# A change to a kernel

A Trainium2 kernel in raw Bass. Each change is traced through the code before it is run; then its result is given, and at the end why.

## The inputs

From the reference program:

~~~python
kernel_name = 'mk_xattn_seq_d2_seqx_r8_6b010e'
~~~

The reference program's inputs, by name, type and shape:

~~~text
x: float32 [64, 128, 160]
ctx_768: float32 [64, 77, 96]
L0_xattn_n1_g: float32 [160]
L0_xattn_n1_b: float32 [160]
L0_xattn_q1: float32 [160, 160]
L0_xattn_k1: float32 [160, 160]
L0_xattn_v1: float32 [160, 160]
L0_xattn_o1_w: float32 [160, 160]
L0_xattn_o1_b: float32 [160]
L0_xattn_n2_g: float32 [160]
L0_xattn_n2_b: float32 [160]
L0_xattn_q2: float32 [160, 160]
L0_xattn_k2: float32 [96, 160]
L0_xattn_v2: float32 [96, 160]
L0_xattn_o2_w: float32 [160, 160]
L0_xattn_o2_b: float32 [160]
L0_xattn_n3_g: float32 [160]
L0_xattn_n3_b: float32 [160]
L0_xattn_ff_w1: float32 [160, 1280]
L0_xattn_ff_b1: float32 [1280]
L0_xattn_ff_w2: float32 [640, 160]
L0_xattn_ff_b2: float32 [160]
L1_xattn_g1: float32 [160]
L1_xattn_be1: float32 [160]
L1_xattn_wq1: float32 [160, 1280]
L1_xattn_wk1: float32 [160, 1280]
L1_xattn_wv1: float32 [160, 1280]
L1_xattn_wo1: float32 [1280, 160]
L1_xattn_bo1: float32 [160]
L1_xattn_g2: float32 [160]
L1_xattn_be2: float32 [160]
L1_xattn_wq2: float32 [160, 1280]
L1_xattn_wk2: float32 [96, 1280]
L1_xattn_wv2: float32 [96, 1280]
L1_xattn_wo2: float32 [1280, 160]
L1_xattn_bo2: float32 [160]
L1_xattn_g3: float32 [160]
L1_xattn_be3: float32 [160]
L1_xattn_w_ff1: float32 [160, 1280]
L1_xattn_b_ff1: float32 [1280]
L1_xattn_w_ff2: float32 [640, 160]
L1_xattn_b_ff2: float32 [160]
~~~

## The kernel

This version passes the check below. Parts that the changes do not touch are left out, as marked.

~~~python
import numpy as np
import concourse.bass as bass
from concourse import mybir
from contextlib import ExitStack
F32 = mybir.dt.float32
F32R = mybir.dt.float32r
ALU = mybir.AluOpType
ACT = mybir.ActivationFunctionType
AX = mybir.AxisListType
P = 128
SEQS, TOK, D = 64, 128, 160
CTX_TOK, CTX_D = 77, 96
HEADS = 20
FF = 640
MAIN = 128
REM = D - MAIN
STACK = 3 * REM
GROUP = 4
GROUPS = HEADS // GROUP
PAIR = 2
PSTEPS = PAIR * GROUPS
QSTEPS = 2 * PSTEPS
PAIRS = SEQS // PAIR
# ... lines 24 to 29 stand in the diff
    return not isinstance(count, int) or count > 0
def address(engine, value):
    return value if isinstance(value, int) else engine.snap(value)
def clear(nc, semaphores):
    with nc.Block() as block:
        @block.sync
        def _(sp):
            for semaphore in semaphores:
                sp.sem_clear(semaphore)
class Machine:
    def __init__(self, nc):
        self.nc, self.stage_semaphores = nc, []
    def semaphore(self, ctx, name):
        self.stage_semaphores.append(ctx.enter_context(self.nc.semaphore(name)))
# ... lines 44 to 47 left out
class Norm:
    def __init__(self, m, ctx, tag, bank, done_reading):
        nc = m.nc
        sb = lambda name, shape, dt=F32: ctx.enter_context(nc.sbuf_tensor(f"{tag}_{name}", shape, dt))
        sem = lambda name: m.semaphore(ctx, f"{tag}_{name}")
# ... lines 53 to 68 left out
        self.s_biased = sem("x_biased")
# ... lines 70 to 106 left out
    def gpsimd_bias(self, e, n, seq):
        nc, m = self.m.nc, self.m
        if due(n + 1):
            e.wait_ge(self.s_h, n + 1)
        nc.gpsimd.tensor_tensor(m.xpair(seq), m.xpair(seq), m.out_bias[:].unsqueeze(1).broadcast_to([P, PAIR, D]),
                                ALU.add).then_inc(self.s_biased, 1)
    def tensor_transpose(self, e, n):
# ... lines 114 to 121 left out
        for part in range(2):
            for a in range(PAIR):
                last = nc.tensor.transpose(self.bank[:, part * PAIR * P + a * P: part * PAIR * P + (a + 1) * P],
                                           self.h[:, a, part * P:(part + 1) * P], self.m.ident[:])
        last.then_inc(self.s_hT, 1)
    def scalar_affine(self, e, n, par, parts_used):
# ... lines 128 to 132 left out
        for part in range(2):
            nc.scalar.activation(self.y[:, part, :], self.bank[:, part * PAIR * P:(part + 1) * PAIR * P], ACT.Identity,
                                 bias=m.norm_cols[:, 2 * part + 1:2 * part + 2],
                                 scale=m.norm_cols[:, 2 * part:2 * part + 1]).then_inc(self.s_y, 1)
# ... lines 137 to 141 left out
        nc.scalar.copy(self.high[par][:], self.y[:, 0, :]).then_inc(self.s_high, 1)
        nc.scalar.copy(self.yhigh[:], self.y[:, 1, :]).then_inc(self.s_high, 1)
    def vector_split(self, e, n, par):
        nc, m = self.m.nc, self.m
        if due(n * 2 + 2):
            e.wait_ge(self.s_high, n * 2 + 2)
# ... lines 148 to 154 stand in the diff
        sem = lambda name: m.semaphore(ctx, f"{tag}_{name}")
        WIDE = 1280
        plain = [[sb(f"plain{i}{part}", [P, WIDE]) for part in range(2)] for i in range(len(jobs))]
        scaled = [sb(f"scaled{part}", [P, WIDE]) for part in range(2)]
        rem_high = sb("rem_high", [P, WIDE], F32R)
        s_load = [sem(f"load{i}") for i in range(len(jobs))]
        s_extra = sem("extra")
        s_x = sem("x_in")
        s_scaled = sem("scaled")
# ... lines 164 to 170 stand in the diff
        for i, (src, parts, cols, scale, thrice) in enumerate(jobs):
            for part in range(2 if src.shape[0] == D else 1):
                units.append((i, part, STACK if part else min(MAIN, src.shape[0]), thrice or scale != 1.0))
        @block.sync
        def _(sp):
            for i, (src, parts, cols, scale, thrice) in enumerate(jobs):
                rows = min(MAIN, src.shape[0])
                sp.dma_start(plain[i][0][0:rows, 0:cols], src[0:rows, :]).then_inc(s_load[i], 16)
                if src.shape[0] == D:
                    for c in range(3):
                        sp.dma_start(plain[i][1][c * REM:(c + 1) * REM, 0:cols], src[MAIN:D, :]).then_inc(s_load[i], 16)
            for dst, src in x_loads:
# ... lines 183 to 196 stand in the diff
            laid = rems = 0
            for u, (i, part, rows, first) in enumerate(units):
                src, (high, low, stack), cols, scale, thrice = jobs[i]
                wide = GROUPS * P if thrice else cols
                w = (scaled[part] if first else plain[i][part])[0:rows, 0:wide]
                laid += first
                if first:
                    act.wait_ge(s_scaled, laid)
                else:
                    act.wait_ge(s_load[i], 16 * (4 if src.shape[0] == D else 1))
                if part and rems:
                    act.wait_ge(s_rest, u - 1)
                rems += part
                nc.scalar.copy((rem_high if part else high)[0:rows, 0:wide], w).then_inc(s_high, 1)
            act.wait_ge(s_extra, 16 * len(extra_loads))
        @block.vector
        def _(dve):
            zeros = 0
            for u, (i, part, rows, first) in enumerate(units):
                src, (high, low, stack), cols, scale, thrice = jobs[i]
                wide = GROUPS * P if thrice else cols
                w = plain[i][part][0:rows, 0:cols]
                dve.wait_ge(s_load[i], 16 * (4 if src.shape[0] == D else 1))
                if first and u >= 2:
                    dve.wait_ge(s_rest, u - 1)
                if thrice:
                    t, dh = scaled[part][0:rows, 0:wide], cols // HEADS
                    nc.vector.memset(t, 0.0).then_inc(s_zero, 1)
                    zeros += 1
                    dve.wait_ge(s_zero, zeros)
                    nc.vector.tensor_scalar(
                        t.rearrange("p (h c) -> p h c", h=HEADS)[:, :, 0:3 * dh].rearrange("p h (c d) -> p h c d", c=3),
                        w.rearrange("p (h d) -> p h d", h=HEADS).unsqueeze(2).broadcast_to([rows, HEADS, 3, dh]),
                        scale, None, ALU.mult).then_inc(s_scaled, 1)
                    w = t
                elif first:
                    nc.vector.tensor_scalar(scaled[part][0:rows, 0:wide], w, scale, None, ALU.mult).then_inc(s_scaled, 1)
                    w = scaled[part][0:rows, 0:wide]
                dve.wait_ge(s_high, u + 1)
                if part:
                    nc.vector.scalar_tensor_tensor(
                        out=stack[0:rows, 0:wide], in0=rem_high[0:rows, 0:wide].bitcast(F32),
                        scalar=m.minus_last_row[0:rows, 0:1], in1=w, op0=ALU.mult, op1=ALU.add).then_inc(s_rest, 1)
                else:
                    nc.vector.tensor_tensor(low[0:rows, 0:wide], w, high[0:rows, 0:wide].bitcast(F32),
                                            ALU.subtract).then_inc(s_rest, 1)
def products(nc, out, pairs):
    for i, (stationary, moving) in enumerate(pairs):
        last = nc.tensor.matmul(out, stationary, moving, start=(i == 0), stop=(i == len(pairs) - 1))
    return last
def norm_loads(m, g, b, out_bias):
    loads = []
    for c, v in ((0, g), (1, b)):
        col = v.rearrange("(n a) -> n a", a=1)
# ... lines 251 to 254 left out
def attention(m, tag, dh, cross, g, b, wq, wk, wv, wo, bo, context, x_loads=()):
    nc = m.nc
    small = dh < 32
    NK = CTX_TOK if cross else TOK
    TILES = GROUPS if small else HEADS * dh // P
# ... lines 260 to 277 stand in the diff
        bank = lambda name: ctx.enter_context(nc.psum_tensor(f"{tag}_{name}_bank", [P, 512], F32))
        packed = small or cross
        scores_banks = ctx.enter_context(nc.psum_tensor(f"{tag}_scores_banks", [P, 2, 512], F32))
        SCORES_LAG = 1 if packed else 0
        def head_scores(k, j):
# ... lines 283 to 288 stand in the diff
        if small:
            qstack = [sb(f"qstack{i}", [P, TILES, PAIR * P], F32R) for i in range(2)]
            kstack = sb("kstack", [P, TILES, PAIR * NK], F32R)
            kblocks = [sb(f"kblocks{i}", [P, TILES, PAIR, GROUP * NK], F32R) for i in range(2)]
# ... lines 293 to 307 stand in the diff
            ctx_low = [sb(f"ctx_low{i}", [P, PAIR * NK], F32R) for i in range(2)]
        s_ctx = [sem(f"ctx_in{i}") for i in range(2)]
        s_ctxT = sem("ctxT")
        s_scores = sem("scores")
        s_negmax = sem("negmax_ready")
        s_exp = sem("exp")
        s_rsums = sem("rsums_ready")
        s_probs = sem("probs_ready")
# ... lines 316 to 321 stand in the diff
        s_qkproj = sem("qkproj")
        s_qkhigh = sem("qkhigh")
        s_qk = sem("qk_ready")
        s_kblocks = [sem(f"kblocks{i}_ready") for i in range(2)]
# ... lines 326 to 332 stand in the diff
        number = lambda q, k: q * QSTEPS + k
        pair_of = lambda q, k: q * 2 + k // PSTEPS
        seq_of = lambda q, k: q * 4 + k // GROUPS
        def tile_at(q, k):
            s = k % PSTEPS
            if not live(pair_of(q, k) + 1, PAIRS):
                return None
            return s, (k // PSTEPS + 1) % 2, (pair_of(q, k) + 1) * PSTEPS + s
        def chunk_at(q, k):
            s = k % PSTEPS
# ... lines 343 to 361 stand in the diff
            def step(q, k):
                n, ahead = number(q, k), pair_of(q, k) + 2
                if cross and k % PSTEPS == 0 and live(ahead, PAIRS):
                    par = (k // PSTEPS) % 2
                    source = context(address(sp, q * 4 + 2 * (k // PSTEPS) + 4))
                    if due(ahead - 1):
                        sp.wait_ge(s_ctxT, ahead - 1)
                    sp.dma_start(ctx_in[par][0:NK, :, :], source).then_inc(s_ctx[par], 16)
                if small and k % PSTEPS == GROUPS and live(ahead - 1, PAIRS):
                    par = (k // PSTEPS + 1) % 2
                    if isinstance(n, int) and n < 0:
                        sp.wait_ge(s_zero, len(zeroed))
                    if due((ahead - 1) * PSTEPS + GROUPS):
                        sp.wait_ge(s_qk, (ahead - 1) * PSTEPS + GROUPS)
                    for j in range(GROUP):
                        rows = slice(32 * j, 32 * j + 32)
                        sp.dma_start(kblocks[par][rows, :, :, j * NK:(j + 1) * NK].bitcast(F32),
                                     kstack[rows, :, :].bitcast(F32).rearrange("p t (a k) -> p t a k", a=PAIR)).then_inc(s_kblocks[par], 16)
            run(sp, step)
        @block.gpsimd
# ... lines 382 to 394 stand in the diff
                    nc.gpsimd.tensor_tensor(probs[i][:], probs[i][:], rsums[i][:].unsqueeze(2).broadcast_to([P, GROUP, NK]),
                                            ALU.mult).then_inc(s_probs, 1)
            run(pool, step)
        @block.scalar
        def _(act):
            def step(q, k):
                n, s, ahead = number(q, k), k % PSTEPS, pair_of(q, k) + 2
                tile = tile_at(q, k)
                if tile and small:
# ... lines 404 to 409 left out
                    nc.scalar.copy(qk_high[t % 2][:, 0:width], qk_bank[:, 0:width]).then_inc(s_qkhigh, 1)
                if live(n, STEPS):
                    i = k % 4
                    if due(n + 1):
                        act.wait_ge(s_negmax, n + 1)
# ... lines 415 to 422 stand in the diff
                    if due(r + 1):
                        act.wait_ge(s_qkproj, r + 1)
                    if due(n):
                        act.wait_ge(s_scores, n)
                    if cross:
                        if isinstance(n, int) and n < 0:
                            act.wait_ge(s_zero, len(zeroed))
                        nc.scalar.copy(qk[par][:, t, 0:PAIR * P], qk_bank[:, 0:PAIR * P])
                        for half in range(2):
                            rows = slice(half * dh, (half + 1) * dh)
                            last = nc.scalar.copy(
                                qk[par][rows, t, PAIR * P:].rearrange("p (a b k) -> p a b k", a=PAIR, b=2)[:, :, half, :],
                                qk_bank[rows, PAIR * P:PAIR * P + PAIR * NK].rearrange("p (a k) -> p a k", a=PAIR))
# ... lines 436 to 448 stand in the diff
                    if due(r + 1):
                        act.wait_ge(s_vproj, r + 1)
                    if due((pair_of(q, k) - 1) * PSTEPS + (a + 1) * GROUPS):
# ... lines 452 to 458 stand in the diff
                        nc.scalar.copy(v[slot][0:NK, c * GROUP:(c + 1) * GROUP, :],
                                       v_bank[0:NK, 0:VCH].rearrange("p (h d) -> p h d", h=GROUP)).then_inc(s_v, 1)
                if s == 4 and live(ahead, PAIRS):
                    norm.scalar_affine(act, ahead, (k // PSTEPS) % 2, (s_vproj, (ahead - 1) * VN))
                if cross and s == 6 and live(ahead, PAIRS):
# ... lines 464 to 466 left out
                    if due((ahead - 1) * VN):
                        act.wait_ge(s_vproj, (ahead - 1) * VN)
                    nc.scalar.copy(ctx_high[par][0:CTX_D, :], h_bank[0:CTX_D, 0:PAIR * NK]).then_inc(s_ctx_high, 1)
            run(act, step)
        @block.vector
        def _(dve):
            def step(q, k):
                n, s, ahead = number(q, k), k % PSTEPS, pair_of(q, k) + 2
                seq_ahead = q * 4 + 2 * (k // PSTEPS) + 4
                if s == 1 and live(ahead, PAIRS):
                    norm.wait_stats(dve, ahead)
                if live(n, STEPS):
                    if due(n + 1):
                        dve.wait_ge(s_scores, n + 1)
                    if due(n - 3):
                        dve.wait_ge(s_exp, n - 3)
                    if packed:
                        heads, best = scores_banks[:, k % 2, 0:GROUP * NK].rearrange("p (h k) -> p h k", h=GROUP), negmax[k % 4][:]
                    else:
                        heads = scores_banks[:, :, 0:2 * NK].rearrange("p b (c k) -> p b c k", c=2)
                        best = negmax[k % 4][:].rearrange("p (c b) -> p b c", b=2)
# ... lines 488 to 494 stand in the diff
                    if due(n - 4):
                        dve.wait_ge(s_probs, n - 4)
                    nc.vector.reciprocal(rsums[i][:], sums[i][:]).then_inc(s_rsums, 1)
                tile = tile_at(q, k)
                if tile and small:
# ... lines 500 to 502 left out
                    if s == 0:
                        if due(16 * GROUP * half(q, k)):
                            dve.wait_ge(s_kblocks[(par + 1) % 2], 16 * GROUP * half(q, k))
                    width = PAIR * NK if t < GROUPS else PAIR * P
                    stack, minus = (kstack, m.minus_last8) if t < GROUPS else (qstack[par], m.minus_low8)
# ... lines 508 to 534 stand in the diff
                    norm.vector_stats(dve, ahead, seq_ahead)
                if s == 2 and live(ahead, PAIRS):
                    norm.vector_h(dve, ahead, seq_ahead)
                if s == 5 and live(ahead, PAIRS):
                    norm.vector_split(dve, ahead, (k // PSTEPS) % 2)
                if cross and s == 7 and live(ahead, PAIRS):
# ... lines 541 to 543 left out
                    nc.vector.tensor_tensor(ctx_low[par][0:CTX_D, :], h_bank[0:CTX_D, 0:PAIR * NK],
                                            ctx_high[par][0:CTX_D, :].bitcast(F32), ALU.subtract).then_inc(s_ctx_split, 1)
# ... lines 546 to 549 left out
        def _(pe):
            def step(q, k):
# ... lines 552 to 577 left out
                if tile:
# ... lines 579 to 590 left out
                    if not small or t >= GROUPS:
                        last = products(nc, qk_bank[:, 0:PAIR * P],
# ... lines 593 to 597 left out
                    elif cross:
                        ch, cl = ctx_high[tpar][0:CTX_D, :], ctx_low[tpar][0:CTX_D, :]
                        last = products(nc, kout, [(kh[0:CTX_D, cols], ch), (kh[0:CTX_D, cols], cl), (kl[0:CTX_D, cols], ch)])
# ... lines 601 to 613 stand in the diff
                    ca, c, slot, r = chunk
# ... lines 615 to 620 stand in the diff
                        tok = slice(ca * NK, (ca + 1) * NK)
                        ch, cl = ctx_high[tpar][0:CTX_D, tok], ctx_low[tpar][0:CTX_D, tok]
                        last = products(nc, v_bank[0:NK, 0:VCH],
                                        [(ch, vh[0:CTX_D, cols]), (ch, vl[0:CTX_D, cols]), (cl, vh[0:CTX_D, cols])])
                    else:
                        tok = slice(ca * P, (ca + 1) * P)
                        hh, hl, hs = norm.high[tpar][:, tok], norm.low[tpar][:, tok], norm.stack[tpar][0:STACK, tok]
# ... lines 628 to 658 stand in the diff
                    norm.tensor_transpose(pe, ahead)
                if cross and s == 6 and live(ahead, PAIRS):
                    cpar = (k // PSTEPS) % 2
                    if due(ahead * 2 + 2):
                        pe.wait_ge(norm.s_y, ahead * 2 + 2)
                    pe.wait_ge(s_ctx[cpar], (q + (k // PSTEPS + 2) // 2 + 1) * 16 if cpar == 0 else (q + (k // PSTEPS + 1) // 2 + 1) * 16)
                    for b2 in range(PAIR):
                        last = nc.tensor.transpose(h_bank[0:CTX_D, b2 * NK:(b2 + 1) * NK], ctx_in[cpar][0:NK, b2, :], m.ident[0:NK, 0:NK])
                    last.then_inc(s_ctxT, 1)
            run(pe, step)
def feed_forward(m, tag, gelu, g, b, w1, b1, w2, b2, out=None):
    nc = m.nc
    TILES = FF // P
    bias1 = m.bias1
    loads = norm_loads(m, g, b, b2)
# ... lines 674 to 676 left out
    with ExitStack() as ctx:
        sb = lambda name, shape, dt=F32: ctx.enter_context(nc.sbuf_tensor(f"{tag}_{name}", shape, dt))
        sem = lambda name: m.semaphore(ctx, f"{tag}_{name}")
        bank = lambda name: ctx.enter_context(nc.psum_tensor(f"{tag}_{name}_bank", [P, 512], F32))
        up_bank = [bank(f"up{i}") for i in range(2)]
        y_bank = [[bank(f"y{i}{a}") for a in range(PAIR)] for i in range(2)]
        h_bank = bank("h")
        s_never = sem("unused")
        norm = Norm(m, ctx, tag, h_bank, lambda n: (s_never, 0))
# ... lines 686 to 691 left out
        s_resid = sem("resid")
        s_store = sem("store")
        ctx.callback(m.end_stage)
        block = ctx.enter_context(nc.Block())
        BODY = 2 * TILES
        number = lambda q, k: q * BODY + k
# ... lines 698 to 704 stand in the diff
                    step(q, k)
            for k in range(BODY + 4):
                step(QUADS - 1, k)
        @block.sync
        def _(sp):
            if out is None:
                return
            def step(q, k):
                n = number(q, k)
                if (k - 3) % TILES == TILES - 1 and live(n - 3, TOTAL):
                    seq = address(sp, q * 4 + 2 * ((k - 3) // TILES))
                    if due(pair_of(q, k - 3) + 1):
                        sp.wait_ge(s_resid, pair_of(q, k - 3) + 1)
                    sp.dma_start(out[bass.ds(seq, PAIR), :, :].rearrange("s p d -> p s d"), m.xpair(seq)).then_inc(s_store, 16)
            run(sp, step)
            sp.wait_ge(s_store, 16 * PAIRS)
# ... lines 721 to 732 stand in the diff
            def step(q, k):
                n, s, ahead = number(q, k), k % TILES, pair_of(q, k) + 1
                if live(n, TOTAL):
                    if due(n + 1):
                        act.wait_ge(s_up, n + 1)
                    if due(n - 1):
# ... lines 739 to 752 stand in the diff
                    if due(n + 1):
                        dve.wait_ge(s_gate, n + 1)
                    if due(n - 1):
                        dve.wait_ge(s_down, n - 1)
                    nc.vector.scalar_tensor_tensor(out=act_t[k % 2][:], in0=up_bank[k % 2][:, 0:PAIR * P],
                                                   scalar=bias1[:, s:s + 1], in1=gate[k % 2][:], op0=ALU.add,
                                                   op1=ALU.mult).then_inc(s_hidden, 1)
                if (k - 3) % TILES == TILES - 1 and live(n - 3, TOTAL):
                    seq, ypar = q * 4 + 2 * ((k - 3) // TILES), ((k - 3) // TILES) % 2
                    if due(n - 2):
                        dve.wait_ge(s_down, n - 2)
                    if due(pair_of(q, k - 3) + 1):
                        dve.wait_ge(norm.s_biased, pair_of(q, k - 3) + 1)
                    for a in range(PAIR):
                        xt = m.xs(seq, a)
                        last = nc.vector.tensor_tensor(xt, y_bank[ypar][a][:, 0:D], xt, ALU.add)
                    last.then_inc(s_resid, 1)
                if live(ahead, PAIRS):
                    if s == 0:
# ... lines 772 to 780 stand in the diff
            def step(q, k):
                n, s, ahead = number(q, k), k % TILES, pair_of(q, k) + 1
                par = (k // TILES) % 2
                if live(n, TOTAL):
                    if s == 0:
                        pe.wait_ge(norm.s_split, pair_of(q, k) + 1)
# ... lines 787 to 790 left out
                    for half in range(2):
                        cols = slice(half * FF + s * P, half * FF + (s + 1) * P)
                        last = products(nc, up_bank[k % 2][:, half * PAIR * P:(half + 1) * PAIR * P],
                                        [(wh[:, cols], hh), (wh[:, cols], hl), (wl[:, cols], hh), (ws[0:STACK, cols], hs)])
                    last.then_inc(s_up, 1)
                if live(n - 2, TOTAL):
# ... lines 797 to 799 left out
                    if t == 0:
                        if due(pair_of(q, k - 2) - 1):
                            pe.wait_ge(s_resid, pair_of(q, k - 2) - 1)
                    for a in range(PAIR):
# ... lines 804 to 810 stand in the diff
    m = Machine(nc)
    with ExitStack() as ctx:
        sb = lambda name, shape, dt=F32: ctx.enter_context(nc.sbuf_tensor(name, shape, dt))
        m.x = sb("x_tokens", [P, SEQS * D])
        m.wparts = [[sb(f"w{i}_{part}", [P, 1280], F32R) for part in ("high", "low", "stack")] for i in range(3)]
        m.wo = sb("w_out", [P, 10, D])
# ... lines 817 to 819 left out
        m.ident = sb("ident", [P, P])
# ... lines 821 to 831 left out
        with ExitStack() as c0:
            s_pool = m.semaphore(c0, "const_pool")
            c0.callback(m.end_stage)
            block = c0.enter_context(nc.Block())
            @block.gpsimd
            def _(pool):
                made = [0]
                def link(instruction):
                    made[0] += 1
                    instruction.then_inc(s_pool, 1)
                    pool.wait_ge(s_pool, made[0])
                link(nc.gpsimd.memset(m.ident[:], 0.0))
                link(nc.gpsimd.affine_select(out=m.ident[:], in_=m.ident[:], compare_op=ALU.not_equal, fill=1.0, base=0,
                                             pattern=[[-1, P]], channel_multiplier=1))
                link(nc.gpsimd.memset(m.minus_half[:], -0.5))
                link(nc.gpsimd.memset(m.eps[:], EPS))
                for tile, row in ((m.minus_low_row, 1), (m.minus_last_row, 2)):
                    link(nc.gpsimd.memset(tile[:], 0.0))
                    link(nc.gpsimd.memset(tile[row * REM:(row + 1) * REM, :], -1.0))
                link(nc.gpsimd.memset(band[:], -1.0))
                for i in range(2):
                    lo = 8 * (i + 1)
                    link(nc.gpsimd.affine_select(out=band[:, i, :], in_=band[:, i, :], compare_op=ALU.is_ge, fill=0.0, base=-lo,
                                                 pattern=[[-32, GROUP]], channel_multiplier=1))
                    link(nc.gpsimd.affine_select(out=band[:, i, :], in_=band[:, i, :], compare_op=ALU.is_ge, fill=0.0,
                                                 base=lo + 7, pattern=[[32, GROUP]], channel_multiplier=-1))
            @block.vector
            def _(dve):
                dve.wait_ge(s_pool, 13)
                for i, tile in enumerate((m.minus_low8, m.minus_last8)):
                    nc.vector.tensor_reduce(out=tile[:], in_=band[:, i, :], axis=AX.X, op=ALU.add)
        x_in, c_in = A["x"], A["ctx_768"]
        context = lambda seq: c_in[bass.ds(seq, PAIR), :, :].rearrange("s p d -> p s d")
        CH = 4
        x_loads = [(m.x[:, i * CH * D:(i + 1) * CH * D].rearrange("p (s d) -> p s d", d=D),
                    x_in[i * CH:(i + 1) * CH, :, :].rearrange("s p d -> p s d")) for i in range(SEQS // CH)]
# ... lines 868 to 888 left out
~~~

## The check

Each version is built for the chip and then run in the instruction-level simulator with its race detector on. The run must end, and the outputs must be finite and agree with the reference within bounds. A version can fail by a data race, a semaphore race, a deadlock, NaN or inf, wrong values, a read of memory that it has not written, or a refusal by the build. The simulator fills memory that was never written with NaN and refuses most reads of bytes that still belong to an earlier tile. The race detector takes semaphore waits and drains, with what follows from them, as order. Queue order serves between TensorE's matmuls and transposes, except in the row-tile case below; on another engine it does not order a compute instruction's write after an earlier compute instruction's read, whatever the distance. It also counts as data races, when nothing orders them, two engines on one PSUM bank and 32-partition quadrant, reads included; two matmuls from different row tiles of one tiling mode into one bank and quadrant; and two Pool instructions in which different Q7 cores both read or both write the same 16 partitions, the cores being counted from each operand's start partition. A wait on an engine's compute instruction covers its earlier compute instructions. Most reads of SBUF or PSUM bytes last written under another tensor's name are refused, padding included.

## Change 1, to the kernel above

~~~diff
--- before.py
+++ after.py
@@ -24,6 +24,7 @@
 QUADS = SEQS // (2 * PAIR)
 STEPS = SEQS * GROUPS
 EPS = 1e-5
+MOVES = (1, 3)
 def live(value, total):
     return not isinstance(value, int) or 0 <= value < total
 def due(count):
@@ -148,7 +149,7 @@
         nc.vector.tensor_tensor(self.low[par][:], self.y[:, 0, :], self.high[par][:].bitcast(F32), ALU.subtract)
         nc.vector.scalar_tensor_tensor(out=self.stack[par][:], in0=self.yhigh[:].bitcast(F32), scalar=m.minus_low_row[:, 0:1],
                                        in1=self.y[:, 1, :], op0=ALU.mult, op1=ALU.add).then_inc(self.s_split, 1)
-def prepare_weights(m, tag, jobs, extra_loads, fills=(), x_loads=()):
+def prepare_weights(m, tag, jobs, extra_loads, x_loads=()):
     nc = m.nc
     with ExitStack() as ctx:
         sb = lambda name, shape, dt=F32: ctx.enter_context(nc.sbuf_tensor(f"{tag}_{name}", shape, dt))
@@ -164,7 +165,6 @@
         s_high = sem("high")
         s_rest = sem("rest")
         s_zero = sem("zero")
-        s_fill = sem("fill")
         ctx.callback(m.end_stage)
         block = ctx.enter_context(nc.Block())
         units = []
@@ -183,14 +183,8 @@
                 sp.dma_start(dst, src).then_inc(s_x, 16)
             if x_loads:
                 sp.wait_ge(s_x, 16 * len(x_loads))
-        @block.gpsimd
-        def _(pool):
-            for dst in fills:
-                nc.gpsimd.memset(dst, 0.0).then_inc(s_fill, 1)
         @block.scalar
         def _(act):
-            if fills:
-                act.wait_ge(s_fill, len(fills))
             with nc.allow_non_contiguous_dma(reason="small parameters, one value per partition"):
                 for dst, src in extra_loads:
                     act.dma_start(dst, src).then_inc(s_extra, 16)
@@ -260,18 +254,14 @@
     inner = HEADS * dh
     scale = float(dh) ** -0.5
     VCH = inner if small else inner // GROUPS
-    KD = CTX_D if cross else MAIN
     wo_tiles = m.wo[:, 0:TILES, :]
     loads = norm_loads(m, g, b, bo)
-    fills = []
     if small:
-        fills.append(wo_tiles)
-        for j in range(GROUP):
-            loads.append((m.wo[32 * j:32 * j + dh, 0:TILES, :], wo.rearrange("(g j d) n -> j d g n", g=GROUPS, j=GROUP)[j]))
+        loads += [(m.wo[0:MAIN, 0, :], wo[0:MAIN, :]), (m.wo[0:REM, 1, :], wo[MAIN:D, :])]
     else:
         loads.append((wo_tiles, wo.rearrange("(t p) n -> p t n", p=P)))
     prepare_weights(m, tag + "w", [(wq, m.wparts[0], inner, scale, small), (wk, m.wparts[1], inner, 1.0, small),
-                                   (wv, m.wparts[2], inner, 1.0, False)], loads, fills, x_loads)
+                                   (wv, m.wparts[2], inner, 1.0, False)], loads, x_loads)
     with ExitStack() as ctx:
         sb = lambda name, shape, dt=F32: ctx.enter_context(nc.sbuf_tensor(f"{tag}_{name}", shape, dt))
         sem = lambda name: m.semaphore(ctx, f"{tag}_{name}")
@@ -283,6 +273,9 @@
             bank, col = (k % 2, j * NK) if packed else (j % 2, (j // 2) * NK)
             return scores_banks[:, bank, col:col + NK]
         pt_bank, out_bank, qk_bank, v_bank, y_bank, h_bank = (bank(x) for x in ("pt", "out", "qk", "v", "y", "h"))
+        out_banks, flips = (out_bank, v_bank), y_bank[:, 2 * P:4 * P]
+        if small:
+            v_bank = y_bank
         s_ctx_high = sem("ctx_high")
         s_ctx_split = sem("ctx_split")
         norm = Norm(m, ctx, tag, h_bank, (lambda n: (s_ctx_split, n)) if cross else (lambda n: (s_ctx_split, 0)))
@@ -293,15 +286,19 @@
             qk_high = [sb(f"qk_high{i}", [P, 512], F32R) for i in range(2)]
         else:
             qk = [sb(f"qk{i}", [P, TILES, PAIR * P + PAIR * NK * (2 if cross else 1)]) for i in range(2)]
-        VW = 32 if small else dh
+        VW = dh + 1 if small else dh
+        T_LAG, V_LAG, Y_LAG = (2, 3, 6) if small else (3, 4, 5)
         v = [sb(f"v{i}", [P, HEADS, VW]) for i in range(4)]
         probs = [sb(f"probs{i}", [P, GROUP, NK]) for i in range(4)]
         negmax = [sb(f"negmax{i}", [P, GROUP]) for i in range(4)]
         sums = [sb(f"sums{i}", [P, GROUP]) for i in range(4)]
         rsums = [sb(f"rsums{i}", [P, GROUP]) for i in range(4)]
         probsT = [sb(f"probsT{i}", [P, GROUP, P]) for i in range(2)]
-        OT = 1 if small else 2
+        OT = 2
         outT = [sb(f"outT{i}", [P, OT * P]) for i in range(2)]
+        if small:
+            heads_out = sb("heads_out", [P, HEADS, dh])
+            out_rsums = sb("out_rsums", [P, HEADS, 1])
         if cross:
             ctx_in = [sb(f"ctx_in{i}", [P, PAIR, CTX_D]) for i in range(2)]
             ctx_high = [sb(f"ctx_high{i}", [P, PAIR * NK], F32R) for i in range(2)]
@@ -316,6 +313,8 @@
         s_pt = sem("pt")
         s_probsT = sem("probsT_ready")
         s_out = sem("heads_out")
+        s_divided = sem("divided")
+        s_outflip = sem("outflip")
         s_outT = sem("outT_ready")
         s_wo = sem("wo")
         s_resid = sem("resid")
@@ -326,7 +325,8 @@
         s_vproj = sem("vproj")
         s_v = sem("v_ready")
         s_zero = sem("zeroed")
-        zeroed = [t[:] for t in kblocks + v] if small else [t[:, :, PAIR * P:] for t in qk] if cross else []
+        zeroed = [t[:] for t in kblocks] if small else [t[:, :, PAIR * P:] for t in qk] if cross else []
+        s_ones = sem("ones")
         VN = PAIR if small else PSTEPS
         ctx.callback(m.end_stage)
         block = ctx.enter_context(nc.Block())
@@ -343,19 +343,23 @@
             if not live(pair_of(q, k) + 1, PAIRS):
                 return None
             if small:
-                if s not in (GROUPS, GROUPS + 1):
+                if s not in (GROUPS + 2, GROUPS + 3):
                     return None
-                a, c = s - GROUPS, 0
+                a, c = s - GROUPS - 2, 0
             else:
                 a, c = s // GROUPS, s % GROUPS
             return a, c, (2 * (k // PSTEPS + 1) + a) % 4, (pair_of(q, k) + 1) * VN + (a if small else s)
+        def scalar_moves(k):
+            return small and k % GROUPS in MOVES
+        def gathered_at(k):
+            return out_banks[(k // GROUPS) % 2][:, 0:HEADS * VW].rearrange("p (h d) -> p h d", d=VW)
         def run(engine, step):
             for k in range(-2 * PSTEPS, QSTEPS):
                 step(0, k)
             with engine.Fori(1, QUADS - 1) as q:
                 for k in range(QSTEPS):
                     step(q, k)
-            for k in range(QSTEPS + 5):
+            for k in range(QSTEPS + 7):
                 step(QUADS - 1, k)
         @block.sync
         def _(sp):
@@ -382,13 +386,16 @@
         def _(pool):
             for t in zeroed:
                 nc.gpsimd.memset(t.bitcast(F32) if t.dtype == F32R else t, 0.0).then_inc(s_zero, 1)
+            if small:
+                for t in v:
+                    nc.gpsimd.memset(t[:], 1.0).then_inc(s_ones, 1)
             def step(q, k):
                 n, s, ahead = number(q, k), k % PSTEPS, pair_of(q, k) + 2
                 if s == 1 and live(ahead, PAIRS):
                     norm.gpsimd_rstd(pool, ahead)
                 if s == 3 and live(ahead, PAIRS):
                     norm.gpsimd_bias(pool, ahead, q * 4 + 2 * (k // PSTEPS) + 4)
-                if live(n - 1, STEPS):
+                if not small and live(n - 1, STEPS):
                     i = (k - 1) % 4
                     if due(n):
                         pool.wait_ge(s_rsums, n)
@@ -415,8 +422,12 @@
                     if due(n - 3):
                         act.wait_ge(s_pt, n - 3)
                     for j in range(GROUP):
-                        last = nc.scalar.activation(probs[i][:, j, :], head_scores(k, j), ACT.Exp,
-                                                    bias=negmax[i][:, j:j + 1], scale=1.0, accum_out=sums[i][:, j:j + 1])
+                        if small:
+                            last = nc.scalar.activation(probs[i][:, j, :], head_scores(k, j), ACT.Exp,
+                                                        bias=negmax[i][:, j:j + 1], scale=1.0)
+                        else:
+                            last = nc.scalar.activation(probs[i][:, j, :], head_scores(k, j), ACT.Exp,
+                                                        bias=negmax[i][:, j:j + 1], scale=1.0, accum_out=sums[i][:, j:j + 1])
                     last.then_inc(s_exp, 1)
                 if tile and not small:
                     t, par, r = tile
@@ -436,13 +447,20 @@
                         last.then_inc(s_qk, 1)
                     else:
                         nc.scalar.copy(qk[par][:, t, :], qk_bank[:, :]).then_inc(s_qk, 1)
-                if small and live(n - 3, STEPS):
-                    i = (k - 3) % 2
-                    if due(n - 2):
-                        act.wait_ge(s_out, n - 2)
-                    if due(n - 4):
-                        act.wait_ge(s_wo, n - 4)
-                    nc.scalar.copy(outT[i][:], out_bank[:, 0:OT * P]).then_inc(s_outT, 1)
+                if scalar_moves(k - T_LAG) and live(n - T_LAG, STEPS):
+                    if due(n - T_LAG + 1):
+                        act.wait_ge(s_pt, n - T_LAG + 1)
+                    if due(n - T_LAG - 1):
+                        act.wait_ge(s_out, n - T_LAG - 1)
+                    nc.scalar.copy(probsT[(k - T_LAG) % 2][0:NK, :, :], pt_bank[0:NK, :].rearrange("p (h k) -> p h k", h=GROUP))\
+                        .then_inc(s_probsT, 1)
+                if small and live(n - 5, STEPS) and (k - 5) % GROUPS == GROUPS - 1:
+                    seq = seq_of(q, k - 5)
+                    if due(seq + 1):
+                        act.wait_ge(s_outflip, seq + 1)
+                    if due(seq - 1):
+                        act.wait_ge(s_wo, seq - 1)
+                    nc.scalar.copy(outT[((k - 5) // GROUPS) % 2][:], flips).then_inc(s_outT, 1)
                 chunk = chunk_at(q, k)
                 if chunk:
                     a, c, slot, r = chunk
@@ -452,7 +470,7 @@
                         act.wait_ge(s_out, (pair_of(q, k) - 1) * PSTEPS + (a + 1) * GROUPS)
                     if small:
                         if isinstance(n, int) and n < 0:
-                            act.wait_ge(s_zero, len(zeroed))
+                            act.wait_ge(s_ones, len(v))
                         nc.scalar.copy(v[slot][0:NK, :, 0:dh], v_bank[0:NK, 0:inner].rearrange("p (h d) -> p h d", h=HEADS))\
                             .then_inc(s_v, 1)
                     else:
@@ -488,7 +506,7 @@
                     nc.vector.tensor_reduce(out=best, in_=heads, axis=AX.X, op=ALU.max, negate=True).then_inc(s_negmax, 1)
                 if s == 1 and live(ahead, PAIRS):
                     norm.vector_moments(dve, ahead)
-                if live(n - 1, STEPS):
+                if not small and live(n - 1, STEPS):
                     i = (k - 1) % 4
                     if due(n):
                         dve.wait_ge(s_exp, n)
@@ -508,27 +526,43 @@
                     nc.vector.scalar_tensor_tensor(out=stack[:, t % GROUPS, :], in0=qk_high[t % 2][:, 0:width].bitcast(F32),
                                                    scalar=minus[:, 0:1], in1=qk_bank[:, 0:width], op0=ALU.mult,
                                                    op1=ALU.add).then_inc(s_qk, 1)
-                if live(n - 2, STEPS):
-                    i = k % 2
-                    if due(n - 1):
-                        dve.wait_ge(s_pt, n - 1)
+                if small and live(n - V_LAG, STEPS) and (k - V_LAG) % GROUPS == GROUPS - 1:
+                    seq = seq_of(q, k - V_LAG)
+                    if due(n - V_LAG + 1):
+                        dve.wait_ge(s_out, n - V_LAG + 1)
+                    if due(seq):
+                        dve.wait_ge(s_divided, seq)
+                    nc.vector.reciprocal(out_rsums[:], gathered_at(k - V_LAG)[:, :, dh:VW]).then_inc(s_rsums, 1)
+                if not scalar_moves(k - T_LAG) and live(n - T_LAG, STEPS):
+                    i = (k - T_LAG) % 2
+                    if due(n - T_LAG + 1):
+                        dve.wait_ge(s_pt, n - T_LAG + 1)
+                    if due(n - T_LAG - 1):
+                        dve.wait_ge(s_out, n - T_LAG - 1)
+                    nc.vector.tensor_copy(probsT[i][0:NK, :, :], pt_bank[0:NK, :].rearrange("p (h k) -> p h k", h=GROUP))\
+                        .then_inc(s_probsT, 1)
+                if not small and live(n - 4, STEPS):
+                    i = (k - 4) % 2
                     if due(n - 3):
                         dve.wait_ge(s_out, n - 3)
-                    nc.vector.tensor_copy(probsT[i][0:NK, :, :], pt_bank[0:NK, :].rearrange("p (h k) -> p h k", h=GROUP))\
-                        .then_inc(s_probsT, 1)
-                if not small and live(n - 3, STEPS):
-                    i = (k - 3) % 2
-                    if due(n - 2):
-                        dve.wait_ge(s_out, n - 2)
-                    if due(n - 4):
-                        dve.wait_ge(s_wo, n - 4)
+                    if due(n - 5):
+                        dve.wait_ge(s_wo, n - 5)
                     nc.vector.tensor_copy(outT[i][:], out_bank[:, 0:OT * P]).then_inc(s_outT, 1)
-                if live(n - 4, STEPS) and (k - 4) % GROUPS == GROUPS - 1:
-                    seq = seq_of(q, k - 4)
-                    if due(n - 3):
-                        dve.wait_ge(s_wo, n - 3)
-                    if due(pair_of(q, k - 4) + 1):
-                        dve.wait_ge(norm.s_biased, pair_of(q, k - 4) + 1)
+                if small and live(n - 4, STEPS) and (k - 4) % GROUPS == GROUPS - 1:
+                    seq, gathered = seq_of(q, k - 4), gathered_at(k - 4)
+                    if due(seq + 1):
+                        dve.wait_ge(s_rsums, seq + 1)
+                    if due(seq):
+                        dve.wait_ge(s_outflip, seq)
+                    nc.vector.tensor_tensor(heads_out[:], gathered[:, :, 0:dh], out_rsums[:].broadcast_to([P, HEADS, dh]),
+                                            ALU.mult).then_inc(s_divided, 1)
+                if live(n - Y_LAG, STEPS) and (k - Y_LAG) % GROUPS == GROUPS - 1:
+                    seq = seq_of(q, k - Y_LAG)
+                    done = seq + 1 if small else n - Y_LAG + 1
+                    if due(done):
+                        dve.wait_ge(s_wo, done)
+                    if due(pair_of(q, k - Y_LAG) + 1):
+                        dve.wait_ge(norm.s_biased, pair_of(q, k - Y_LAG) + 1)
                     xt = m.x1(seq)
                     nc.vector.tensor_tensor(xt, y_bank[:, 0:D], xt, ALU.add).then_inc(s_resid, 1)
                 if s == 0 and live(ahead, PAIRS):
@@ -601,13 +635,13 @@
                     else:
                         last = products(nc, kout, [(kh[:, cols], hh), (kh[:, cols], hl), (kl[:, cols], hh), (ks[0:STACK, cols], hs)])
                     last.then_inc(s_qkproj, 1)
-                if live(n - 2, STEPS):
-                    if due(n - 1):
-                        pe.wait_ge(s_probs, n - 1)
-                    if due(n - 2):
-                        pe.wait_ge(s_probsT, n - 2)
+                if live(n - T_LAG, STEPS):
+                    if due(n - T_LAG + 1):
+                        pe.wait_ge(s_exp if small else s_probs, n - T_LAG + 1)
+                    if due(n - T_LAG):
+                        pe.wait_ge(s_probsT, n - T_LAG)
                     for j in range(GROUP):
-                        last = nc.tensor.transpose(pt_bank[0:NK, j * P:(j + 1) * P], probs[(k - 2) % 4][:, j, :], m.ident[:])
+                        last = nc.tensor.transpose(pt_bank[0:NK, j * P:(j + 1) * P], probs[(k - T_LAG) % 4][:, j, :], m.ident[:])
                     last.then_inc(s_pt, 1)
                 chunk = chunk_at(q, k)
                 if chunk:
@@ -615,6 +649,8 @@
                     tpar = (k // PSTEPS + 1) % 2
                     if due(r):
                         pe.wait_ge(s_v, r)
+                    if small and due(2 * pair_of(q, k)):
+                        pe.wait_ge(s_resid, 2 * pair_of(q, k))
                     cols = slice(c * VCH, (c + 1) * VCH)
                     vh, vl, vs = m.wparts[2]
                     if cross:
@@ -628,31 +664,57 @@
                         last = products(nc, v_bank[:, 0:VCH],
                                         [(hh, vh[:, cols]), (hh, vl[:, cols]), (hl, vh[:, cols]), (hs, vs[0:STACK, cols])])
                     last.then_inc(s_vproj, 1)
-                if live(n - 3, STEPS):
-                    if due(n - 2):
-                        pe.wait_ge(s_probsT, n - 2)
+                if small and live(n - V_LAG, STEPS):
+                    g3, slot, gathered = (k - V_LAG) % GROUPS, ((k - V_LAG) // GROUPS) % 4, gathered_at(k - V_LAG)
+                    if due(n - V_LAG + 1):
+                        pe.wait_ge(s_probsT, n - V_LAG + 1)
+                    if g3 == 0:
+                        if due(seq_of(q, k - V_LAG) - 1):
+                            pe.wait_ge(s_divided, seq_of(q, k - V_LAG) - 1)
+                        pe.wait_ge(s_v, seq_of(q, k - V_LAG) + 1)
+                    for j in range(GROUP):
+                        last = nc.tensor.matmul(gathered[:, g3 * GROUP + j, :], probsT[(k - V_LAG) % 2][0:NK, j, :],
+                                                v[slot][0:NK, g3 * GROUP + j, :], start=True, stop=True)
+                    last.then_inc(s_out, 1)
+                if small and live(n - 5, STEPS) and (k - 5) % GROUPS == GROUPS - 1:
+                    seq = seq_of(q, k - 5)
+                    if due(seq + 1):
+                        pe.wait_ge(s_divided, seq + 1)
+                    if due(seq):
+                        pe.wait_ge(s_resid, seq)
+                    if s == PSTEPS - 1 and live(pair_of(q, k) + 1, PAIRS):
+                        pe.wait_ge(s_v, (pair_of(q, k) + 2) * VN)
+                    flat = heads_out[:].rearrange("p h d -> p (h d)")
+                    nc.tensor.transpose(flips[:, 0:P], flat[:, 0:MAIN], m.ident[:])
+                    nc.tensor.transpose(flips[0:REM, P:2 * P], flat[:, MAIN:D], m.ident[:]).then_inc(s_outflip, 1)
+                if small and live(n - 6, STEPS) and (k - 6) % GROUPS == GROUPS - 1:
+                    seq, flat = seq_of(q, k - 6), outT[((k - 6) // GROUPS) % 2]
+                    if due(seq + 1):
+                        pe.wait_ge(s_outT, seq + 1)
+                    products(nc, y_bank[:, 0:D], [(flat[:, 0:P], m.wo[:, 0, :]), (flat[0:REM, P:2 * P], m.wo[0:REM, 1, :])])\
+                        .then_inc(s_wo, 1)
+                if not small and live(n - V_LAG, STEPS):
                     if due(n - 3):
-                        pe.wait_ge(s_outT, n - 3)
-                    g3, slot = (k - 3) % GROUPS, ((k - 3) // GROUPS) % 4
+                        pe.wait_ge(s_probsT, n - 3)
+                    if due(n - 4):
+                        pe.wait_ge(s_outT, n - 4)
+                    g3, slot = (k - 4) % GROUPS, ((k - 4) // GROUPS) % 4
                     if g3 == 0:
-                        if small:
-                            pe.wait_ge(s_v, seq_of(q, k - 3) + 1)
-                        else:
-                            pe.wait_ge(s_v, (seq_of(q, k - 3) + 1) * GROUPS)
+                        pe.wait_ge(s_v, (seq_of(q, k - 4) + 1) * GROUPS)
                     for j in range(GROUP):
-                        rows, col = (32 * j, 0) if small else (dh * (j % 2), j // 2)
+                        rows, col = dh * (j % 2), j // 2
                         last = nc.tensor.matmul(out_bank[rows:rows + VW, col * P:(col + 1) * P], v[slot][0:NK, g3 * GROUP + j, :],
-                                                probsT[(k - 3) % 2][0:NK, j, :], start=True, stop=True)
+                                                probsT[(k - 4) % 2][0:NK, j, :], start=True, stop=True)
                     last.then_inc(s_out, 1)
-                if live(n - 4, STEPS):
-                    g4 = (k - 4) % GROUPS
-                    if due(n - 3):
-                        pe.wait_ge(s_outT, n - 3)
+                if not small and live(n - 5, STEPS):
+                    g4 = (k - 5) % GROUPS
+                    if due(n - 4):
+                        pe.wait_ge(s_outT, n - 4)
                     if g4 == 0:
-                        if due(seq_of(q, k - 4)):
-                            pe.wait_ge(s_resid, seq_of(q, k - 4))
+                        if due(seq_of(q, k - 5)):
+                            pe.wait_ge(s_resid, seq_of(q, k - 5))
                     for t in range(OT):
-                        last = nc.tensor.matmul(y_bank[:, 0:D], outT[(k - 4) % 2][:, t * P:(t + 1) * P], m.wo[:, g4 * OT + t, :],
+                        last = nc.tensor.matmul(y_bank[:, 0:D], outT[(k - 5) % 2][:, t * P:(t + 1) * P], m.wo[:, g4 * OT + t, :],
                                                 start=(g4 == 0 and t == 0), stop=(g4 == GROUPS - 1 and t == OT - 1))
                     last.then_inc(s_wo, 1)
                 if s == 4 and live(ahead, PAIRS):
@@ -698,7 +760,7 @@
         pair_of = lambda q, k: q * 2 + k // TILES
         TOTAL = PAIRS * TILES
         def run(engine, step):
-            for k in range(-TILES, BODY):
+            for k in range(-2 * TILES, BODY):
                 step(0, k)
             with engine.Fori(1, QUADS - 1) as q:
                 for k in range(BODY):
@@ -721,12 +783,12 @@
         @block.gpsimd
         def _(pool):
             def step(q, k):
-                s, ahead = k % TILES, pair_of(q, k) + 1
+                s, ahead = k % TILES, pair_of(q, k) + 2
                 if live(ahead, PAIRS):
                     if s == 1:
                         norm.gpsimd_rstd(pool, ahead)
-                    if s == 2:
-                        norm.gpsimd_bias(pool, ahead, q * 4 + 2 * (k // TILES) + 2)
+                    if s == 4:
+                        norm.gpsimd_bias(pool, ahead, q * 4 + 2 * (k // TILES) + 4)
             run(pool, step)
         @block.scalar
         def _(act):
@@ -739,14 +801,14 @@
                         act.wait_ge(s_hidden, n - 1)
                     nc.scalar.activation(gate[k % 2][:], up_bank[k % 2][:, PAIR * P:], gelu,
                                          bias=bias1[:, TILES + s:TILES + s + 1], scale=1.0).then_inc(s_gate, 1)
-                if s == 2 and live(ahead, PAIRS):
+                if s == 1 and live(ahead, PAIRS):
                     norm.scalar_affine(act, ahead, (k // TILES + 1) % 2, (s_up, (ahead - 1) * TILES))
             run(act, step)
         @block.vector
         def _(dve):
             def step(q, k):
-                n, s, ahead = number(q, k), k % TILES, pair_of(q, k) + 1
-                seq_ahead = q * 4 + 2 * (k // TILES) + 2
+                n, s, ahead = number(q, k), k % TILES, pair_of(q, k) + 2
+                seq_ahead = q * 4 + 2 * (k // TILES) + 4
                 if s == 1 and live(ahead, PAIRS):
                     norm.wait_stats(dve, ahead)
                 if live(n, TOTAL):
@@ -772,9 +834,10 @@
                         norm.vector_stats(dve, ahead, seq_ahead)
                     if s == 1:
                         norm.vector_moments(dve, ahead)
+                    if s == 3:
                         norm.vector_h(dve, ahead, seq_ahead)
-                    if s == 3:
-                        norm.vector_split(dve, ahead, (k // TILES + 1) % 2)
+                if s == 2 and live(ahead - 1, PAIRS):
+                    norm.vector_split(dve, ahead - 1, (k // TILES + 1) % 2)
             run(dve, step)
         @block.tensor
         def _(pe):
@@ -804,7 +867,7 @@
                         last = nc.tensor.matmul(y_bank[ypar][a][:, 0:D], act_t[k % 2][:, a * P:(a + 1) * P], m.wo[:, t, :],
                                                 start=(t == 0), stop=(t == TILES - 1))
                     last.then_inc(s_down, 1)
-                if s == 2 and live(ahead, PAIRS):
+                if s == 0 and live(ahead, PAIRS):
                     norm.tensor_transpose(pe, ahead)
             run(pe, step)
 def build(nc, A, out):
~~~

### Trace

1. The diff, in order.
- `MOVES = (1, 3)` is added. `prepare_weights` loses `fills`, `s_fill`, the Pool memset block and the ACT wait.
- Small attention loads `m.wo` as two slabs: slot 0 with 128 rows, slot 1 with rows 0:32.
- `out_banks` is `(out_bank, v_bank)`, `flips` is `y_bank[:, 2*P:4*P]`, and small `v_bank` becomes `y_bank`.
- `VW` is 9, the lags are (2, 3, 6) or (3, 4, 5), `OT` is 2, and `heads_out`, `out_rsums`, `s_divided`, `s_outflip` and `s_ones` are new.
- Small V chunks move to s = 7, 8, and the tail is 7 steps.
- Pool sets `v` to 1.0, and Pool and DVE normalization is skipped for small.
- ACT takes part of the `probsT` copies, and its `outT` copy now reads `flips`. DVE gets a reciprocal and a divide.
- PE gets a gathered product, two flips, one output product, and shifted lags where not small.
- In feed-forward, statistics and h run one pair earlier, and transpose, affine and split move to s = 0, 1, 2.

2. Removed fills. The old small `m.wo` had padding rows, which needed zeros. The new reads are `m.wo[:, 0, :]` and `m.wo[0:REM, 1, :]`, exactly the loaded rows. ACT ends with `act.wait_ge(s_extra, 16 * len(extra_loads))`. The fill wait went with its increments, so this closes.

3. Ones column of V. Pool writes all four `v` tiles with 1.0, one `s_ones` each. ACT waits for 4 while n < 0, then copies into `[:, :, 0:dh]`, columns 0:8 of 9. PE reads column 8 after `s_v`, which ACT incremented after its wait. The column survives every reuse. Closed.

4. Does `s_probsT`, incremented by both ACT and DVE, make a semaphore race? With T_LAG = 2, step m = 1 and m = 3 are ACT's and m = 0, 2, 4 are DVE's. The copy of m waits `s_pt >= m+1`, and PE issues transposes m only after `s_probsT >= m`. So copy 1 cannot start before copy 0 has incremented. All increments form one chain, and `pt_bank` is never shared in time. Reuse of `probsT[m%2]` waits `s_out >= m-1`, which covers m-2. Closed.

5. Gathered banks. Sequence 0 uses `out_bank` and sequence 1 the old `v_bank`, 180 columns of 512. Each head is one `start=True, stop=True` matmul. By the Trainium skill's PSUM page `first_mm` clears bits and not data, so the neighbours' finished columns stay. Sequence 2 waits `s_divided >= 1`, the divide of sequence 0. The reciprocal for sequence 0 at k = 7 waits `s_out >= 5`, and the divide at k = 8 waits `s_rsums >= 1`. `heads_out` reuse waits `s_outflip >= seq`. Closed.

6. Can V, the flips and the output product collide in the one `y_bank`? For pair p the trips are:
- s = 4: flips of sequence 2p-1, after `s_resid >= 2p-1`.
- s = 5: its product, after `s_outT >= 2p`, hence after ACT's read of `flips`. DVE's residual waits `s_wo >= 2p`.
- s = 7: V of pair p+1 waits `s_resid >= 2p`, so DVE has left the bank. At s = 8 it also waits for ACT's previous V copy.
- s = 9: flips of sequence 2p wait `s_v >= (p+2)*2`, both V copies, and `s_resid >= 2p`.
- Next s = 0: product of sequence 2p after ACT's flip copy.
In the prologue, pair 0's V is at k = -3 and -2 with no residual due. For pair 31 no V follows, so the `s_v` wait is skipped. The bank has one user at a time, and none of the waits looks ahead of its producer. Closed.

7. Extent of the flip data. PE writes
`nc.tensor.transpose(flips[:, 0:P], flat[:, 0:MAIN], m.ident[:])`, which is `y_bank[0:128, 256:384]`, and
`nc.tensor.transpose(flips[0:REM, P:2 * P], flat[:, MAIN:D], m.ident[:])`, which is `y_bank[0:32, 384:512]`.
ACT reads
`nc.scalar.copy(outT[((k - 5) // GROUPS) % 2][:], flips)`, which is `y_bank[0:128, 256:512]`. Who wrote partitions 32:128, columns 384:512? Those are 96 partitions of 128 fp32 columns.

8. Candidates under that name in this stage: V products write `v_bank[:, 0:VCH]`, columns 0:160. The output product writes `y_bank[:, 0:D]`, columns 0:160. The flips are as in step 7. No Pool memset can help, as GpSimd cannot reach PSUM, and `zeroed` holds only `kblocks`. The skill notes that a matmul may set bits on inactive partitions of a written quadrant but leaves the data, and partitions 32:128 are other quadrants anyway. An earlier stage using the bank would have another tensor name, which is refused too. Parts of the PE and DVE bodies are left out, but they are unchanged lines of a version that used `y_bank` only for its 160-column output in every printed place.

9. Does it matter that the consumer is narrow? The product takes only `flat[0:REM, P:2 * P]`, so the unwritten values never enter the result. The ACT copy itself still reads them. At k = 9, sequence 0, it is the first such read, on every schedule. Finding: a read of never-written PSUM.

10. Lags where not small. Step m goes scores m, transpose m+3, V product m+4, output m+5. `outT[(k-4)%2]` waits `s_wo >= n-5`, covering step n-6. `probs[k%4]` waits `s_pt >= n-3`, covering n-4. The residual waits `s_wo >= n-4`, equal to the last of the sequence. The OT = 2 copy reads `out_bank[:, 0:256]`, and heads fill rows `dh*(j%2)` and columns `j//2`; with dh = 64 that is all 128 rows. Closed.

11. Feed-forward. The range now starts at -2*5 = -10, where `pair_of` is -2 and ahead is 0. h is made at s = 3, bias at s = 4 after `s_h`, transpose at the next s = 0, affine at 1, split at 2, and PE waits `s_split` at the following pair's s = 0. The affine's `s_up` wait of p*5 frees the buffer used by pair p-1. Waits inside `Norm` are left out, so its h reuse cannot be followed here.

12. Weighing. Banks, counters and lags hold where printed. The fault met first, and certain, is ACT's full-height copy of `flips`, whose second half has only 32 written partitions. The forecast is that the first attention stage stops at a read of memory never written. The alternative label would be NaN on the way, since that fill is NaN and ACT's copy reads it.

Verdict before the run: it reads memory that it has not written, or goes out of bounds (chance of passing: 9 in 100).

### Result

The version read memory that it had not written, or went out of bounds.

~~~text
RuntimeError: Attempt to read data for psum tensor a0_y_bank (id: 6) accessed memory that's partially uninitialized
~~~

## Trying a fix

Steps 7 to 9 found this: `a0_y_bank` is the bank behind `flips`, and its uninitialized part is partitions 32:128 of columns 384:512, read by ACT's full copy. The repair must copy only the two rectangles that PE writes; the product reads exactly those.

~~~diff
--- before.py
+++ after.py
@@ -461,5 +461,7 @@
                     if due(seq - 1):
                         act.wait_ge(s_wo, seq - 1)
-                    nc.scalar.copy(outT[((k - 5) // GROUPS) % 2][:], flips).then_inc(s_outT, 1)
+                    flat = outT[((k - 5) // GROUPS) % 2]
+                    nc.scalar.copy(flat[:, 0:P], flips[:, 0:P])
+                    nc.scalar.copy(flat[0:REM, P:2 * P], flips[0:REM, P:2 * P]).then_inc(s_outT, 1)
                 chunk = chunk_at(q, k)
                 if chunk:
~~~

Both copies now read only bytes that the two transposes wrote, and the product reads only bytes that the copies wrote. The increment stays at one per sequence, on the second copy, and a wait on it covers the first. Both copies follow the existing waits on `s_outflip` and `s_wo`. No space is added. The remaining risk is a later fault that the stop hid, most likely in the feed-forward buffers of `Norm`, whose waits are partly left out. Chance of passing: 82 in 100.

The patched version passed the check.

The run confirms that copying the two written rectangles removes the refused read. It does not show that the repair must take this form: writing the other 96 partitions of those columns once, ordered before the first copy, would also meet the rule. It does not confirm the left-out waits inside `Norm` one by one, and the patched version was not run on a chip. The patch cures the fault and adds no wait. ACT issues two copies per sequence in place of one, and `s_outT` still rises by one. No part of the change is given up.

## Why change 1 failed

The rule comes from the check: a copy may read only memory that has been written, whatever its consumer uses later. Before the change, four heads of `VW = 32` rows at `32 * j` filled all 128 partitions of the copied `out_bank` columns.

On a chip the stale words would reach only `outT` rows that `flat[0:REM, P:2 * P]` skips, so by the code only the checker objects. No chip run is shown.

The trace in hindsight. The forecast was right, and steps 7 to 9 decided it. Step 8 leaned partly on left-out PE and DVE lines, and the message names only the bank, as partially uninitialized, and not the region. The patched version differs only in that copy and passes, which bears out that the copy read words with no earlier write. Step 11 left the h reuse inside `Norm` open. The failing run does not settle that, nor the `y_bank` sharing of step 6. The patched version keeps the printed order of both and passes the simulator.

To carry over. When a narrow transpose or matmul output is evacuated by one full-tile copy, compare the written partitions and columns with those the copy reads, even if the later consumer uses only the written part.
